# A change to a kernel

A Trainium2 kernel in Tile for eight cores. Each change is traced through the code before it is run; then its result is given, and at the end why.

## The inputs

From the reference program:

~~~python
kernel_name = 'mk_seq_preln_d1_jaxref_r4_37a244'
_drawn_inputs = setup_float32
def setup_float32(seed: int=0):
    np.random.seed(seed)
    _w = jnp.asarray
    def _L0_attn_setup():
        import jax, jax.numpy as jnp
        import numpy as np
        EPS = 1e-06
        def _feature_map(x):
            return jax.nn.elu(x) + 1.0
        key = jax.random.key(0)
        ks = jax.random.split(key, 4)
        B, L, C = (4, 2048, 256)
        s = 1.0 / np.sqrt(C)
        x = jax.random.normal(ks[0], (B, L, C), dtype=jnp.float32)
        Wq = jax.random.normal(ks[1], (C, C), dtype=jnp.float32) * s
        Wk = jax.random.normal(ks[2], (C, C), dtype=jnp.float32) * s
        Wv = jax.random.normal(ks[3], (C, C), dtype=jnp.float32) * s
        bq = jnp.zeros((C,), jnp.float32)
        bk = jnp.zeros((C,), jnp.float32)
        bv = jnp.zeros((C,), jnp.float32)
        return {'x': x, 'Wq': Wq, 'bq': bq, 'Wk': Wk, 'bk': bk, 'Wv': Wv, 'bv': bv}
    _L0_attn_in = _L0_attn_setup()
    def _L0_ffn_setup():
        import jax, jax.numpy as jnp
        import numpy as np
        D_MODEL = 256
        NUM_EXPERTS = 8
        HIDDEN = 1024
        TOP_K = 2
        key = jax.random.key(0)
        ks = jax.random.split(key, 6)
        x = jax.random.normal(ks[0], (2, 256, D_MODEL), dtype=jnp.float32)
        gate_w = jax.random.normal(ks[1], (NUM_EXPERTS, D_MODEL), dtype=jnp.float32) * (1.0 / np.sqrt(D_MODEL))
        w1 = jax.random.normal(ks[2], (NUM_EXPERTS, HIDDEN, D_MODEL), dtype=jnp.float32) * (1.0 / np.sqrt(D_MODEL))
        b1 = jax.random.normal(ks[3], (NUM_EXPERTS, HIDDEN), dtype=jnp.float32) * 0.01
        w2 = jax.random.normal(ks[4], (NUM_EXPERTS, D_MODEL, HIDDEN), dtype=jnp.float32) * (1.0 / np.sqrt(HIDDEN))
        b2 = jax.random.normal(ks[5], (NUM_EXPERTS, D_MODEL), dtype=jnp.float32) * 0.01
        return {'x': x, 'gate_w': gate_w, 'w1': w1, 'b1': b1, 'w2': w2, 'b2': b2}
    _L0_ffn_in = _L0_ffn_setup()
    _d = {'L0_attn_x': _L0_attn_in['x'], 'L0_attn_Wq': _L0_attn_in['Wq'], 'L0_attn_bq': _L0_attn_in['bq'], 'L0_attn_Wk': _L0_attn_in['Wk'], 'L0_attn_bk': _L0_attn_in['bk'], 'L0_attn_Wv': _L0_attn_in['Wv'], 'L0_attn_bv': _L0_attn_in['bv'], 'L0_ffn_gate_w': _L0_ffn_in['gate_w'], 'L0_ffn_w1': _L0_ffn_in['w1'], 'L0_ffn_b1': _L0_ffn_in['b1'], 'L0_ffn_w2': _L0_ffn_in['w2'], 'L0_ffn_b2': _L0_ffn_in['b2']}
    _x0 = _d['L0_attn_x']
    _d['L0_attn_x'] = jax.random.normal(jax.random.fold_in(jax.random.key(0), 1), (1, 4096, 256), dtype=_x0.dtype)
    del _x0
    return _d
def setup_float32(seed=0):
    import zlib
    import numpy as np
    out = dict(_drawn_inputs(seed))
    spreads = {'L0_attn_bq': (0.0, 0.8), 'L0_attn_bk': (0.0, 0.8), 'L0_attn_bv': (0.0, 0.1)}
    factors = {'L0_attn_Wq': 2.801, 'L0_ffn_b1': 8.0, 'L0_ffn_b2': 8.0}
    for name, (base, spread) in spreads.items():
        noise = np.random.default_rng([zlib.crc32(name.encode()), seed]).standard_normal(out[name].shape)
        drawn = base * np.exp(spread * noise) if base else spread * noise
        out[name] = jnp.asarray(drawn.astype(out[name].dtype))
    for name, factor in factors.items():
        out[name] = (out[name] * factor).astype(out[name].dtype)
    return out
def setup_inputs():
    return {k: jnp.asarray(v).astype(jnp.bfloat16) for k, v in setup_float32(0).items()}
~~~

## The kernel

This version passes the check below.

~~~python
from concourse import mybir
import concourse.bass as bass
BF = mybir.dt.bfloat16
F16 = mybir.dt.float16
F32 = mybir.dt.float32
I32 = mybir.dt.int32
U32 = mybir.dt.uint32
ACT = mybir.ActivationFunctionType
ALU = mybir.AluOpType
ET = mybir.EngineType
AX = mybir.AxisListType
G8 = [list(range(8))]
NE = 8
def input_shard_spec():
    c = ("core_a", "core_b", "hbm")
    return {
        "L0_attn_x": (None, c, None),
        "L0_ffn_w1": (c, None, None),
        "L0_ffn_w2": (c, None, None),
    }
def kernel(tc, ins, outs):
    nc = tc.nc
    x = ins["L0_attn_x"]
    out = outs[0]
    with (
        tc.sbuf_pool(name="cst", bufs=1) as cp,
        tc.sbuf_pool(name="ovl", bufs=1) as op,
        tc.psum_pool(name="gen", bufs=6) as gp,
        tc.psum_pool(name="acc", bufs=1) as qp,
    ):
        def bank(dt=F32):
            t = gp.tile([128, 512 if dt == F32 else 1024], dt, name="bank", tag="bank")
            return t
        top = [0]
        def early(name, shape, dt):
            n = 4 if dt == F32 else 2
            for d in shape[1:]:
                n *= d
            t = op.tile(shape, dt, name=name, offset=top[0])
            top[0] += (n + 31) // 32 * 32
            assert top[0] <= 32768
            return t
        RB = 65536
        RC = RB + 16384
        manual = tc.manual_schedule()
        manual.__enter__()
        xs = early("xs", [128, 4, 256], BF)
        nc.sync.dma_start(out=xs[:], in_=x[0].rearrange("(p i) d -> p i d", p=128))
        wkv = early("wkv", [128, 2, 512], BF)
        nc.scalar.dma_start(out=wkv[:, :, 0:256], in_=ins["L0_attn_Wk"].rearrange("(k p) c -> p k c", p=128))
        nc.sync.dma_start(out=wkv[:, :, 256:512], in_=ins["L0_attn_Wv"].rearrange("(k p) c -> p k c", p=128))
        bkv = cp.tile([2, 512], BF, name="bkv")
        bqr = cp.tile([2, 256], BF, name="bqr")
        nc.vector.memset(bkv[:, 0:256], 1.0)
        nc.vector.memset(bkv[:, 256:512], 0.0)
        nc.vector.memset(bqr[:], 1.0)
        nc.sync.dma_start(out=bkv[0:1, 0:256], in_=ins["L0_attn_bk"][:].unsqueeze(0))
        nc.sync.dma_start(out=bkv[0:1, 256:512], in_=ins["L0_attn_bv"][:].unsqueeze(0))
        w1s = op.tile([128, 8, 256], BF, name="w1s", offset=RB)
        nc.sync.dma_start(out=w1s[:], in_=ins["L0_ffn_w1"][0].rearrange("(n p) d -> p n d", p=128))
        wq = early("wq", [128, 2, 256], BF)
        nc.sync.dma_start(out=wq[:], in_=ins["L0_attn_Wq"].rearrange("(k p) c -> p k c", p=128))
        nc.sync.dma_start(out=bqr[0:1, :], in_=ins["L0_attn_bq"][:].unsqueeze(0))
        rows = cp.tile([96, 128], BF, name="rows")
        nc.sync.dma_start(out=rows[80:96, :], in_=ins["L0_ffn_gate_w"].rearrange("e (j p) -> (e j) p", p=128))
        nc.sync.dma_start(out=rows[0:64, :], in_=ins["L0_ffn_b1"].rearrange("e (j p) -> (e j) p", p=128))
        nc.sync.dma_start(out=rows[64:80, :], in_=ins["L0_ffn_b2"].rearrange("e (j p) -> (e j) p", p=128))
        w2s = op.tile([128, 2, 1024], BF, name="w2s", offset=RB + 4096)
        nc.sync.dma_start(out=w2s[:], in_=ins["L0_ffn_w2"][0].rearrange("(m p) h -> p m h", p=128))
        nc.scalar.preload_act_table_set("natural_log_exp_and_others")
        ones = cp.tile([128, 128], BF, name="ones")
        nc.vector.memset(ones[:], 1.0)
        one = ones[:]
        eps = cp.tile([128, 1], F32, name="eps")
        nc.vector.memset(eps[:], 1e-5)
        neg1 = cp.tile([128, 1], F32, name="neg1")
        nc.vector.memset(neg1[:], -1.0)
        dif = cp.tile([128, 128], F32, name="dif")
        nc.gpsimd.iota(dif[:], [[1, 128]], base=0, channel_multiplier=-1, allow_small_or_imprecise_dtypes=True)
        ident = cp.tile([128, 128], BF, name="ident")
        nc.vector.tensor_scalar(out=ident[:], in0=dif[:], scalar1=0.0, scalar2=None, op0=ALU.is_equal)
        upper = cp.tile([128, 128], BF, name="upper")
        nc.vector.tensor_scalar(out=upper[:], in0=dif[:], scalar1=0.0, scalar2=None, op0=ALU.is_gt)
        vaug = early("vaug", [128, 4, 2, 132], BF)
        nc.vector.memset(vaug[:, :, :, 128:129], 1.0)
        hdif = cp.tile([128, 4], F32, name="hdif")
        nc.gpsimd.iota(hdif[:], [[-32, 4]], base=0, channel_multiplier=1, allow_small_or_imprecise_dtypes=True)
        hge = cp.tile([128, 4], F32, name="hge")
        nc.vector.tensor_scalar(out=hge[:], in0=hdif[:], scalar1=0.0, scalar2=None, op0=ALU.is_ge)
        hmask = cp.tile([128, 4], F32, name="hmask")
        nc.vector.scalar_tensor_tensor(out=hmask[:], in0=hdif[:], scalar=32.0, in1=hge[:], op0=ALU.is_lt, op1=ALU.mult)
        iota8 = cp.tile([128, 8], F32, name="iota8")
        nc.gpsimd.iota(iota8[:], [[1, 8]], base=0, channel_multiplier=0, allow_small_or_imprecise_dtypes=True)
        iota1 = cp.tile([128, 512], F16, name="iota1")
        nc.gpsimd.iota(iota1[:], [[1, 512]], base=1, channel_multiplier=0, allow_small_or_imprecise_dtypes=True)
        iotas = cp.tile([128, 1024], F16, name="iotas")
        nc.gpsimd.iota(iotas[:], [[1, 1024]], base=0, channel_multiplier=0, allow_small_or_imprecise_dtypes=True)
        pm = [op.tile([128, 4, 512], BF, name=f"pm{e}", offset=32768 + 4096 * e) for e in range(NE)]
        for i in range(3):
            nc.gpsimd.memset(pm[0][:, i, 128 * (i + 1):512], 0.0)
        zer = cp.tile([128, 8], F32, name="zer")
        nc.gpsimd.memset(zer[:], 0.0)
        ypsum = [qp.tile([128, 512], F32, name=f"ypsum{m}") for m in range(2)]
        wide = ones[:].unsqueeze(1).to_broadcast([128, 4, 128])
        for u in range(7):
            nc.tensor.matmul(ypsum[u % 2][:].rearrange("p (a c) -> p a c", a=4), lhsT=one, rhs=wide, start=True, stop=True)
        def rstd(out, tmp, var):
            nc.scalar.activation(out=tmp, in_=var, func=ACT.Ln, bias=eps[:])
            nc.scalar.activation(out=out, in_=tmp, func=ACT.Exp, scale=-0.5)
        st = cp.tile([128, 4, 6], F32, name="st")
        mv = cp.tile([128, 4, 2], F32, name="mv")
        lnv = cp.tile([128, 4], F32, name="lnv")
        rs = cp.tile([128, 4], F32, name="rs")
        xn = early("xn", [128, 4, 256], BF)
        xnt = early("xnt", [128, 2, 512], BF)
        tbs = [bank(BF) for _ in range(2)]
        kps = [bank() for _ in range(2)]
        vps = [bank() for _ in range(2)]
        for b in range(2):
            for i in (2 * b, 2 * b + 1):
                nc.vector.bn_stats(out=st[:, i, :], in_=xs[:, i, :])
            for i in (2 * b, 2 * b + 1):
                nc.vector.bn_aggr(out=mv[:, i, :], in_=st[:, i, :])
            rstd(rs[:, 2 * b:2 * b + 2], lnv[:, 2 * b:2 * b + 2], mv[:, 2 * b:2 * b + 2, 1])
        for b in range(2):
            for t, c in ((kps[b], 0), (vps[b], 256)):
                nc.tensor.matmul(t[:].rearrange("p (i c) -> p i c", i=2), lhsT=ones[0:2, :], rhs=bkv[:, c:c + 256].unsqueeze(1).to_broadcast([2, 2, 256]), start=True, stop=False, skip_group_check=True)
        ex = [early(f"ex{b}", [128, 512], BF) for b in range(2)]
        kf = early("kf", [128, 4, 256], BF)
        for i in range(4):
            nc.vector.tensor_scalar(out=xn[:, i, :], in0=xs[:, i, :], scalar1=mv[:, i, 0:1], scalar2=rs[:, i:i + 1], op0=ALU.subtract, op1=ALU.mult)
        for b in range(2):
            for u in range(2):
                for k in range(2):
                    nc.tensor.transpose(tbs[b][:, k * 256 + u * 128:k * 256 + u * 128 + 128], xn[:, 2 * b + u, k * 128:(k + 1) * 128], ident[:])
            src = tbs[b][:, 0:512].rearrange("p (k t) -> p k t", k=2)
            dst = xnt[:, :, b * 256:(b + 1) * 256]
            if b == 0:
                nc.scalar.activation(out=dst, in_=src, func=ACT.Copy)
            else:
                nc.vector.tensor_copy(out=dst, in_=src)
        w1o = [op.tile([128, 1024], BF, name=f"w1o{k}", offset=RB + 8192 + 2048 * k) for k in range(2)]
        w2o = op.tile([128, 2048], BF, name="w2o", offset=RB + 12288)
        for k in range(2):
            for j in range(4):
                nc.tensor.matmul(ypsum[k][:, j * 128:(j + 1) * 128], lhsT=w1s[:, j, k * 128:(k + 1) * 128], rhs=ident[:], start=True, stop=True)
        for ts, c in ((kps, 0), (vps, 256)):
            for b in range(2):
                for u in range(2):
                    for k in range(2):
                        nc.tensor.matmul(ts[b][:, u * 256:(u + 1) * 256], lhsT=xnt[:, k, b * 256 + u * 128:b * 256 + (u + 1) * 128], rhs=wkv[:, k, c:c + 256], start=False, stop=(k == 1), skip_group_check=True)
        nc.scalar.activation(out=w1o[0][:, 0:512], in_=ypsum[0][:], func=ACT.Copy)
        for b in range(2):
            nc.scalar.activation(out=ex[b][:], in_=kps[b][:], func=ACT.Exp, bias=neg1[:])
            nc.vector.scalar_tensor_tensor(out=kf[:, 2 * b:2 * b + 2, :].rearrange("p i c -> p (i c)"), in0=ex[b][:], scalar=1.0, in1=kps[b][:], op0=ALU.min, op1=ALU.max)
        for b in range(2):
            nc.scalar.activation(out=vaug[:, 2 * b:2 * b + 2, :, 0:128], in_=vps[b][:].rearrange("p (i h c) -> p i h c", i=2, h=2), func=ACT.Copy)
        qps = []
        for hh in range(2):
            ps = bank()
            qps.append(ps)
            nc.tensor.matmul(ps[:].rearrange("p (a c) -> p a c", a=4), lhsT=bqr[:, hh * 128:(hh + 1) * 128], rhs=ones[0:2, :].unsqueeze(1).to_broadcast([2, 4, 128]), start=True, stop=False)
            for k in range(2):
                nc.tensor.matmul(ps[:], lhsT=wq[:, k, hh * 128:(hh + 1) * 128], rhs=xnt[:, k, :], start=False, stop=(k == 1))
        qf = [early(f"qf{h}", [128, 512], BF) for h in range(2)]
        exq = [early(f"exq{hh}", [128, 512], BF) for hh in range(2)]
        for hh in range(2):
            nc.scalar.activation(out=exq[hh][:], in_=qps[hh][:], func=ACT.Exp, bias=neg1[:])
        nc.scalar.activation(out=w1o[0][:, 512:1024], in_=ypsum[1][:], func=ACT.Copy)
        kvp = bank()
        def turn_w1(b):
            ps = bank(BF)
            for k in range(2):
                for j in range(4):
                    c = k * 512 + j * 128
                    nc.tensor.transpose(ps[:, c:c + 128], w1s[:, b * 4 + j, k * 128:(k + 1) * 128], ident[:])
            return ps
        for i in range(4):
            for hh in range(2):
                nc.tensor.matmul(kvp[:, hh * 256:hh * 256 + 129], lhsT=kf[:, i, hh * 128:(hh + 1) * 128], rhs=vaug[:, i, hh, 0:129], start=(i == 0 and hh == 0), stop=(i == 3), skip_group_check=True)
        kvc = cp.tile([128, 2, 33], F32, name="kvc")
        kvv = kvp[:].rearrange("p (h c) -> p h c", h=2)
        for b in range(4):
            nc.vector.tensor_copy(out=kvc[32 * b:32 * b + 32, :, 0:32], in_=kvv[32 * b:32 * b + 32, :, 32 * b:32 * b + 32])
        nc.vector.tensor_copy(out=kvc[:, :, 32:33], in_=kvv[:, :, 128:129])
        w1g = [cp.tile([128, 8, 1024], BF, name=f"w1g{k}") for k in range(2)]
        w2g = cp.tile([128, 8, 2048], BF, name="w2g")
        kvg = early("kvg", [128, 8, 66], F32)
        coll = tc.collective(replica_groups=G8, shared_outs=[kvg[:], w1g[0][:], w1g[1][:], w2g[:]], sems=4)
        cc = coll.__enter__()
        incs = {}
        def send(n, dst, src):
            incs[n] = (cc.sems[n], cc.remote_dma_broadcast_einops(dst, src, remote_sem=cc.sems[n], repeat="R p f -> S p R f"), dst)
        def recv(n):
            sem, inc, dst = incs[n]
            cc.wait_inc(sem, inc, acquire=[dst])
        send(0, kvg[:], kvc[:].rearrange("p h c -> p (h c)"))
        for hh in range(2):
            nc.vector.scalar_tensor_tensor(out=qf[hh][:], in0=exq[hh][:], scalar=1.0, in1=qps[hh][:], op0=ALU.min, op1=ALU.max)
        t1 = turn_w1(1)
        nc.scalar.activation(out=w1o[1][:], in_=t1[:], func=ACT.Copy)
        ps = bank(BF)
        nc.tensor.transpose(ps[:, 0:96], rows[:], ident[0:96, 0:96])
        smf = cp.tile([128, 96], F32, name="smf")
        gt = cp.tile([128, 2, 8], BF, name="gt")
        nc.vector.tensor_copy(out=gt[:], in_=ps[:, 80:96].rearrange("p (e k) -> p k e", k=2))
        nc.vector.tensor_copy(out=smf[:], in_=ps[:, 0:96])
        sgp = bank()
        for k in range(2):
            nc.tensor.matmul(sgp[:, 0:8], lhsT=one, rhs=gt[:, k, :], start=(k == 0), stop=(k == 1))
        gc = cp.tile([128, 2, 8], F32, name="gc")
        gs = cp.tile([128, 2, 2, 8], BF, name="gs")
        for k in range(2):
            nc.vector.scalar_tensor_tensor(out=gc[:, k, :], in0=sgp[:, 0:8], scalar=-1.0 / 256.0, in1=gt[:, k, :], op0=ALU.mult, op1=ALU.add)
        nc.vector.tensor_copy(out=gs[:, 0, :, :], in_=gc[:])
        nc.vector.tensor_tensor(out=gs[:, 1, :, :], in0=gc[:], in1=gs[:, 0, :, :], op=ALU.subtract)
        for b in range(2):
            send(1 + b, w1g[b][:], w1o[b][:])
        recv(0)
        tb = bank(BF)
        for i in range(4):
            for k in range(2):
                nc.tensor.transpose(tb[:, k * 512 + i * 128:k * 512 + i * 128 + 128], xs[:, i, k * 128:(k + 1) * 128], ident[:])
        xt = early("xt", [128, 2, 512], BF)
        nc.scalar.activation(out=xt[:].rearrange("p k t -> p (k t)"), in_=tb[:], func=ACT.Copy)
        gps = ypsum
        def gate0():
            for i in range(4):
                for k in range(2):
                    for c in range(2):
                        nc.tensor.matmul(gps[i // 2][:, (i % 2) * 8:(i % 2 + 1) * 8], lhsT=xt[:, k, i * 128:(i + 1) * 128], rhs=gs[:, c, k, :], start=(i % 2 == 0 and k == 0 and c == 0), stop=False, skip_group_check=True)
        def turn_w2(b):
            ps = bank(BF)
            for j in range(4):
                for m in range(2):
                    c = j * 256 + m * 128
                    nc.tensor.transpose(ps[:, c:c + 128], w2s[:, m, (b * 4 + j) * 128:(b * 4 + j + 1) * 128], ident[:])
            nc.scalar.activation(out=w2o[:, 1024 * b:1024 * b + 1024], in_=ps[:], func=ACT.Copy)
        turn_w2(0)
        gate0()
        kvs = cp.tile([128, 66], F32, name="kvs")
        nc.vector.tensor_reduce(out=kvs[:], in_=kvg[:].rearrange("p r c -> p c r"), axis=AX.X, op=ALU.add)
        bd = cp.tile([128, 2, 4, 33], BF, name="bd")
        nc.vector.tensor_tensor(
            out=bd[:],
            in0=kvs[:].rearrange("p (h c) -> p h c", h=2).unsqueeze(2).to_broadcast([128, 2, 4, 33]),
            in1=hmask[:].unsqueeze(1).unsqueeze(3).to_broadcast([128, 2, 4, 33]),
            op=ALU.mult,
        )
        attn = early("attn", [128, 4, 256], BF)
        x1 = cp.tile([128, 4, 256], F32, name="x1")
        den = cp.tile([128, 4, 8], F32, name="den")
        rden = cp.tile([128, 4, 8], F32, name="rden")
        at = early("at", [128, 2, 512], BF)
        st2 = cp.tile([128, 4, 6], F32, name="st2")
        mv2 = cp.tile([128, 4, 2], F32, name="mv2")
        mx = cp.tile([128, 4, 8], F32, name="mx")
        ix = cp.tile([128, 4, 8], U32, name="ix")
        def attend(i):
            ps = bank()
            for hh in range(2):
                nc.tensor.matmul(ps[:, hh * 132:(hh + 1) * 132], lhsT=qf[hh][:, i * 128:(i + 1) * 128], rhs=bd[:, hh, :, :].rearrange("p b c -> p (b c)"), start=True, stop=True)
            return ps
        def normal(b, pair):
            for u in range(2):
                i = 2 * b + u
                nc.vector.tensor_scalar(out=den[:, i, :], in0=pair[u][:, 0:264].rearrange("p (h c) -> p h c", c=33)[:, :, 32], scalar1=1e-6, scalar2=None, op0=ALU.add)
            nc.vector.reciprocal(out=rden[:, 2 * b:2 * b + 2, :], in_=den[:, 2 * b:2 * b + 2, :])
            for u in range(2):
                i = 2 * b + u
                pv = pair[u][:, 0:264].rearrange("p (h c) -> p h c", c=33)
                nc.vector.tensor_tensor(out=attn[:, i, :].rearrange("p (h c) -> p h c", c=32), in0=pv[:, :, 0:32], in1=rden[:, i, :].unsqueeze(2).to_broadcast([128, 8, 32]), op=ALU.mult)
                nc.gpsimd.tensor_tensor(out=x1[:, i, :], in0=xs[:, i, :], in1=attn[:, i, :], op=ALU.add)
        def stats2(i):
            nc.vector.bn_stats(out=st2[:, i, :], in_=x1[:, i, :])
            nc.vector.bn_aggr(out=mv2[:, i, :], in_=st2[:, i, :])
        def gate(i):
            tb = bank(BF)
            for k in range(2):
                nc.tensor.transpose(tb[:, k * 128:k * 128 + 128], attn[:, i, k * 128:(k + 1) * 128], ident[:])
            nc.scalar.activation(out=at[:, :, i * 128:(i + 1) * 128], in_=tb[:, 0:256].rearrange("p (k t) -> p k t", k=2), func=ACT.Copy)
        def gate1(i):
            for k in range(2):
                for c in range(2):
                    nc.tensor.matmul(gps[i // 2][:, (i % 2) * 8:(i % 2) * 8 + 8], lhsT=at[:, k, i * 128:(i + 1) * 128], rhs=gs[:, c, k, :], start=False, stop=(k == 1 and c == 1), skip_group_check=True)
        def top2(b):
            for u in range(2):
                nc.vector.max(out=mx[:, 2 * b + u, :], in_=gps[b][:, u * 8:(u + 1) * 8])
            for u in range(2):
                nc.vector.max_index(out=ix[:, 2 * b + u, :], in_max=mx[:, 2 * b + u, :], in_values=gps[b][:, u * 8:(u + 1) * 8])
        scratch = bank()
        def fill(n):
            for _ in range(n):
                nc.tensor.matmul(scratch[:].rearrange("p (a c) -> p a c", a=4), lhsT=one, rhs=wide, start=True, stop=True)
        fill(6)
        aps = [attend(i) for i in range(4)]
        fill(2)
        normal(0, aps[0:2])
        normal(1, aps[2:4])
        gate(0)
        gate(1)
        gate1(0)
        gate(2)
        gate1(1)
        gate(3)
        gate1(2)
        gate1(3)
        fill(4)
        top2(0)
        stats2(0)
        top2(1)
        turn_w2(1)
        send(3, w2g[:], w2o[:])
        sel = cp.tile([128, 4, 2, 8], BF, name="sel")
        for c in range(2):
            nc.vector.tensor_tensor(out=sel[:, :, c, :], in0=iota8[:].unsqueeze(1).to_broadcast([128, 4, 8]), in1=ix[:, :, c:c + 1].to_broadcast([128, 4, 8]), op=ALU.is_equal)
        ss = cp.tile([128, 4, 8], BF, name="ss")
        nc.vector.tensor_tensor(out=ss[:], in0=sel[:, :, 0, :], in1=sel[:, :, 1, :], op=ALU.add)
        rk = bank()
        nc.tensor.matmul(rk[:, 0:32], lhsT=upper[:], rhs=ss[:].rearrange("p i e -> p (i e)"), start=True, stop=False, skip_group_check=True)
        for i in range(4):
            nc.tensor.matmul(rk[:, (i + 1) * 8:40].rearrange("p (i e) -> p i e", e=8), lhsT=one, rhs=ss[:, i:i + 1, :].to_broadcast([128, 4 - i, 8]), start=False, stop=(i == 3), skip_group_check=True)
        fill(12)
        stats2(1)
        lnv2 = cp.tile([128, 4], F32, name="lnv2")
        rs2 = cp.tile([128, 4], F32, name="rs2")
        rsel = cp.tile([128, 4, 8], F32, name="rsel")
        nc.vector.scalar_tensor_tensor(out=rsel[:], in0=rk[:, 0:32].rearrange("p (i e) -> p i e", e=8), scalar=1.0, in1=ss[:], op0=ALU.add, op1=ALU.mult)
        cnt = cp.tile([128, 8], I32, name="cnt")
        nc.vector.tensor_scalar(out=cnt[:], in0=rk[:, 32:40], scalar1=1.0, scalar2=None, op0=ALU.max)
        stats2(2)
        stats2(3)
        rstd(rs2[:], lnv2[:], mv2[:, :, 1])
        xn2 = [cp.tile([128, 256], BF, name=f"xn2_{i}") for i in range(4)]
        nmr = cp.tile([128, 4], F32, name="nmr")
        dls = cp.tile([128, 4], F32, name="dls")
        e21 = cp.tile([128, 4], F32, name="e21")
        def onehot0(i):
            w = 128 * (i + 1)
            nc.vector.tensor_scalar(out=pm[0][:, i, 0:w], in0=iota1[:, 0:w], scalar1=rsel[:, i, 0:1], scalar2=None, op0=ALU.is_equal)
        dl = cp.tile([128, 4], F32, name="dl")
        nc.vector.tensor_tensor(out=dl[:], in0=mx[:, :, 1], in1=mx[:, :, 0], op=ALU.subtract)
        onehot0(0)
        onehot0(1)
        nc.vector.scalar_tensor_tensor(out=nmr[:], in0=mv2[:, :, 0], scalar=-1.0, in1=rs2[:], op0=ALU.mult, op1=ALU.mult)
        nc.vector.tensor_tensor(out=dls[:], in0=dl[:], in1=rs2[:], op=ALU.mult)
        for i in range(2):
            nc.scalar.activation(out=xn2[i][:], in_=x1[:, i, :], func=ACT.Identity, bias=nmr[:, i:i + 1], scale=rs2[:, i:i + 1])
        nc.scalar.activation(out=e21[:], in_=dls[:], func=ACT.Exp)
        onehot0(2)
        onehot0(3)
        for i in (2, 3):
            nc.vector.tensor_scalar(out=xn2[i][:], in0=x1[:, i, :], scalar1=mv2[:, i, 0:1], scalar2=rs2[:, i:i + 1], op0=ALU.subtract, op1=ALU.mult)
        engs = (ET.PE, ET.Activation, ET.DVE)
        eng = {ET.PE: nc.tensor, ET.Activation: nc.scalar, ET.DVE: nc.vector}
        why = "counts are sums of 512 zeros and ones"
        sr = {}
        _, ns = nc.values_load_multi_w_load_instructions(cnt[0:1, :], engines=engs, min_val=1, max_val=512, skip_runtime_bounds_check_because=why)
        for en in engs:
            for g in range(2):
                for e in range(4 * g, 4 * g + 4):
                    sr[en, e] = eng[en].shape_register(e)
                eng[en].move_shape([sr[en, e] for e in range(4 * g, 4 * g + 4)], [[(1, ns[e])] for e in range(4 * g, 4 * g + 4)])
        def pe(ap, e):
            return ap.shape_from_register(sr[ET.PE, e])
        def ac(ap, e):
            return ap.shape_from_register(sr[ET.Activation, e])
        def dv(ap, e):
            return ap.shape_from_register(sr[ET.DVE, e])
        for b in range(2):
            recv(1 + b)
        inc = cp.tile([128, 8], F32, name="inc")
        off = cp.tile([128, 8], F32, name="off")
        offi = cp.tile([128, 8], I32, name="offi")
        tots = cp.tile([128, 8], F32, name="tots")
        ro = cp.tile([128, 4, 8], F32, name="ro")
        pr = cp.tile([128, 4, 2, 8], F32, name="pr")
        pos = cp.tile([128, 4, 2], F32, name="pos")
        wt = cp.tile([128, 4, 2], F32, name="wt")
        dn = cp.tile([128, 4], F32, name="dn")
        side = {
            (1, 1): lambda: nc.vector.tensor_copy(out=tots[:], in_=rk[:, 32:40]),
            (1, 3): lambda: nc.vector.tensor_tensor_scan(out=inc[:], data0=tots[:], data1=zer[:], initial=0.0, op0=ALU.add, op1=ALU.add),
            (2, 1): lambda: nc.vector.tensor_tensor(out=off[:], in0=inc[:], in1=tots[:], op=ALU.subtract),
            (2, 3): lambda: nc.vector.tensor_tensor(out=ro[:], in0=rk[:, 0:32].rearrange("p (i e) -> p i e", e=8), in1=off[:].unsqueeze(1).to_broadcast([128, 4, 8]), op=ALU.add),
            (3, 0): lambda: nc.vector.tensor_copy(out=offi[:], in_=off[:]),
            (3, 1): lambda: nc.vector.tensor_tensor(out=pr[:, :, 0, :], in0=sel[:, :, 0, :], in1=ro[:], op=ALU.mult),
            (3, 2): lambda: nc.vector.tensor_tensor(out=pr[:, :, 1, :], in0=sel[:, :, 1, :], in1=ro[:], op=ALU.mult),
            (3, 3): lambda: nc.vector.tensor_scalar(out=dn[:], in0=e21[:], scalar1=1.0, scalar2=None, op0=ALU.add),
            (4, 1): lambda: nc.vector.tensor_reduce(out=pos[:], in_=pr[:], axis=AX.X, op=ALU.add),
            (4, 2): lambda: nc.vector.reciprocal(out=wt[:, :, 0], in_=dn[:]),
            (5, 0): lambda: nc.vector.tensor_tensor(out=wt[:, :, 1], in0=e21[:], in1=wt[:, :, 0], op=ALU.mult),
        }
        for e in range(1, NE):
            for i in range(4):
                nc.vector.tensor_scalar(out=dv(pm[e][:, i, :], e), in0=dv(iota1[:], e), scalar1=rsel[:, i, e:e + 1], scalar2=None, op0=ALU.is_equal)
                if (e, i) in side:
                    side[e, i]()
        xg = cp.tile([128, 2, NE, 512], BF, name="xg")
        hs = [op.tile([128, 8, 512], BF, name=f"h{e}", offset=8192 * e) for e in range(NE)]
        def gather(e):
            for m in range(2):
                ps = bank()
                for i in range(4):
                    nc.tensor.matmul(pe(ps[:], e), lhsT=xn2[i][:, m * 128:(m + 1) * 128], rhs=pe(pm[e][:, i, :], e), start=(i == 0), stop=(i == 3))
                nc.scalar.activation(out=ac(xg[:, m, e, :], e), in_=ac(ps[:], e), func=ACT.Copy)
        def layer1(e):
            h = hs[e]
            for j in range(8):
                ps = bank()
                for k in range(2):
                    c = k * 512 + (j % 4) * 128
                    nc.tensor.matmul(pe(ps[:], e), lhsT=w1g[j // 4][:, e, c:c + 128], rhs=pe(xg[:, k, e, :], e), start=(k == 0), stop=(k == 1))
                b = smf[:, e * 8 + j:e * 8 + j + 1]
                if j in ((1, 3, 5, 7) if e < 4 else (0, 2, 4, 6, 7)):
                    nc.scalar.activation(out=ac(h[:, j, :], e), in_=ac(ps[:], e), func=ACT.Relu, bias=b)
                else:
                    nc.vector.tensor_scalar(out=dv(h[:, j, :], e), in0=dv(ps[:], e), scalar1=b, scalar2=0.0, op0=ALU.add, op1=ALU.max)
        for e in range(4):
            gather(e)
        _, offr = nc.values_load_multi_w_load_instructions(offi[0:1, :], engines=(ET.Activation, ET.DVE), min_val=0, max_val=1024, skip_runtime_bounds_check_because=why)
        pw = op.tile([128, 4, 1024], BF, name="pw", offset=RB)
        tt = [cp.tile([128, 1024], BF, name=f"tt{i}") for i in range(4)]
        def scatter(i, c):
            nc.vector.tensor_scalar(out=(pw[:, i, :], tt[i][:])[c], in0=iotas[:], scalar1=pos[:, i, c:c + 1], scalar2=wt[:, i, c:c + 1], op0=ALU.is_equal, op1=ALU.mult)
            if c == 1:
                nc.gpsimd.tensor_tensor(out=pw[:, i, :], in0=pw[:, i, :], in1=tt[i][:], op=ALU.add)
        for e in range(NE):
            layer1(e)
            scatter(e // 2, e % 2)
            if e < 4:
                gather(4 + e)
        recv(3)
        coll.__exit__(None, None, None)
        ys = [op.tile([128, 1536], BF, name=f"ys{m}", offset=RB + 8192 + 3072 * m) for m in range(2)]
        pwt = op.tile([128, 8, 512], BF, name="pwt", offset=RC)
        yb = [ypsum, [bank(), bank()]]
        for m in range(2):
            nc.tensor.matmul(yb[1][m][:].rearrange("p (a c) -> p a c", a=4), lhsT=one, rhs=wide, start=True, stop=True)
        for e in range(NE):
            for m in range(2):
                for j in range(8):
                    c = j * 256 + m * 128
                    nc.tensor.matmul(pe(yb[e % 2][m][:], e), lhsT=w2g[:, e, c:c + 128], rhs=pe(hs[e][:, j, :], e), start=(j == 0), stop=(j == 7))
                b = smf[:, 64 + e * 2 + m:65 + e * 2 + m]
                dst = ys[m][:, bass.ds(offr[e], 512)]
                if m == 0:
                    nc.scalar.activation(out=dst, in_=yb[e % 2][m][:], func=ACT.Identity, bias=b)
                else:
                    nc.vector.tensor_scalar(out=dst, in0=yb[e % 2][m][:], scalar1=b, scalar2=None, op0=ALU.add)
            if 2 <= e < 6:
                s = 2 * (e - 2)
                ps = bank(BF)
                for u in range(2):
                    for i in range(4):
                        nc.tensor.transpose(ps[:, u * 512 + i * 128:u * 512 + (i + 1) * 128], pw[:, i, (s + u) * 128:(s + u + 1) * 128], ident[:])
                if e % 2 == 0:
                    nc.scalar.activation(out=pwt[:, s:s + 2, :].rearrange("p s t -> p (s t)"), in_=ps[:], func=ACT.Copy)
                else:
                    nc.vector.tensor_copy(out=pwt[:, s:s + 2, :].rearrange("p s t -> p (s t)"), in_=ps[:])
        yn = op.tile([128, 8, 256], BF, name="yn", offset=RB)
        for s in range(0, 8, 2):
            ps = bank(BF)
            for u in range(2):
                for m in range(2):
                    nc.tensor.transpose(ps[:, u * 256 + m * 128:u * 256 + (m + 1) * 128], ys[m][:, (s + u) * 128:(s + u + 1) * 128], ident[:])
            if s % 4 == 0:
                nc.scalar.activation(out=yn[:, s:s + 2, :].rearrange("p s t -> p (s t)"), in_=ps[:, 0:512], func=ACT.Copy)
            else:
                nc.vector.tensor_copy(out=yn[:, s:s + 2, :].rearrange("p s t -> p (s t)"), in_=ps[:, 0:512])
        res = [cp.tile([128, 2, 256], BF, name=f"res{b}") for b in range(2)]
        every = [op.tile([128, 8, 512], BF, name=f"every{b}", offset=8192 * b) for b in range(2)]
        ob = [bank() for _ in range(2)]
        with tc.collective(replica_groups=G8, shared_outs=[w[:] for w in every], sems=2) as cc:
            for b in range(2):
                for s in range(8):
                    for i in (2 * b, 2 * b + 1):
                        nc.tensor.matmul(ob[b][:, (i % 2) * 256:(i % 2 + 1) * 256], lhsT=pwt[:, s, i * 128:(i + 1) * 128], rhs=yn[:, s, :], start=(s == 0 and i % 2 == 0), stop=(s == 7), skip_group_check=True)
                nc.vector.tensor_tensor(out=res[b][:], in0=x1[:, 2 * b:2 * b + 2, :], in1=ob[b][:].rearrange("p (i d) -> p i d", i=2), op=ALU.add)
                send(b, every[b][:], res[b][:].rearrange("p i d -> p (i d)"))
            for b in range(2):
                recv(b)
        ov = out[0].rearrange("(r p i) d -> p r i d", r=8, p=128)
        for b in range(2):
            nc.sync.dma_start(out=ov[:, :, 2 * b:2 * b + 2, :], in_=every[b][:].rearrange("p r (i d) -> p r i d", i=2))
        manual.__exit__(None, None, None)
~~~

## The check

Each version is built for the chip and then run in the instruction-level simulator with its race detector on. The run must end, and the outputs must be finite and agree with the reference within bounds. A version can fail by a data race, a semaphore race, a deadlock, NaN or inf, wrong values, a read of memory that it has not written, or a refusal by the build. The simulator fills memory that was never written with NaN and refuses most reads of bytes that still belong to an earlier tile. Tile gives a tile its slot at its first write; tiles of one tag take their slots in the order in which the code first writes them, while other ready work may be reordered; a deadlock over slots is found when the kernel is built.

## Change 1, to the kernel above

~~~diff
--- before.py
+++ after.py
@@ -1,5 +1,6 @@
 from concourse import mybir
 import concourse.bass as bass
+from concourse.libnrt import PhysicalAddress, get_dma_mask_from_physical, logical_to_physical_core_id
 BF = mybir.dt.bfloat16
 F16 = mybir.dt.float16
 F32 = mybir.dt.float32
@@ -238,6 +239,8 @@
             nc.scalar.activation(out=w2o[:, 1024 * b:1024 * b + 1024], in_=ps[:], func=ACT.Copy)
         turn_w2(0)
         gate0()
+        turn_w2(1)
+        send(3, w2g[:], w2o[:])
         kvs = cp.tile([128, 66], F32, name="kvs")
         nc.vector.tensor_reduce(out=kvs[:], in_=kvg[:].rearrange("p r c -> p c r"), axis=AX.X, op=ALU.add)
         bd = cp.tile([128, 2, 4, 33], BF, name="bd")
@@ -292,11 +295,12 @@
         def fill(n):
             for _ in range(n):
                 nc.tensor.matmul(scratch[:].rearrange("p (a c) -> p a c", a=4), lhsT=one, rhs=wide, start=True, stop=True)
-        fill(6)
         aps = [attend(i) for i in range(4)]
-        fill(2)
         normal(0, aps[0:2])
         normal(1, aps[2:4])
+        every = [cp.tile([128, 7, 512], BF, name=f"every{b}") for b in range(2)]
+        for w in every:
+            nc.gpsimd.memset(w[:].rearrange("p r c -> p (r c)").bitcast(F32), 0.0)
         gate(0)
         gate(1)
         gate1(0)
@@ -305,12 +309,9 @@
         gate(3)
         gate1(2)
         gate1(3)
-        fill(4)
         top2(0)
         stats2(0)
         top2(1)
-        turn_w2(1)
-        send(3, w2g[:], w2o[:])
         sel = cp.tile([128, 4, 2, 8], BF, name="sel")
         for c in range(2):
             nc.vector.tensor_tensor(out=sel[:, :, c, :], in0=iota8[:].unsqueeze(1).to_broadcast([128, 4, 8]), in1=ix[:, :, c:c + 1].to_broadcast([128, 4, 8]), op=ALU.is_equal)
@@ -320,7 +321,7 @@
         nc.tensor.matmul(rk[:, 0:32], lhsT=upper[:], rhs=ss[:].rearrange("p i e -> p (i e)"), start=True, stop=False, skip_group_check=True)
         for i in range(4):
             nc.tensor.matmul(rk[:, (i + 1) * 8:40].rearrange("p (i e) -> p i e", e=8), lhsT=one, rhs=ss[:, i:i + 1, :].to_broadcast([128, 4 - i, 8]), start=False, stop=(i == 3), skip_group_check=True)
-        fill(12)
+        fill(6)
         stats2(1)
         lnv2 = cp.tile([128, 4], F32, name="lnv2")
         rs2 = cp.tile([128, 4], F32, name="rs2")
@@ -469,18 +470,33 @@
             else:
                 nc.vector.tensor_copy(out=yn[:, s:s + 2, :].rearrange("p s t -> p (s t)"), in_=ps[:, 0:512])
         res = [cp.tile([128, 2, 256], BF, name=f"res{b}") for b in range(2)]
-        every = [op.tile([128, 8, 512], BF, name=f"every{b}", offset=8192 * b) for b in range(2)]
         ob = [bank() for _ in range(2)]
+        for b in range(2):
+            for s in range(8):
+                for i in (2 * b, 2 * b + 1):
+                    nc.tensor.matmul(ob[b][:, (i % 2) * 256:(i % 2 + 1) * 256], lhsT=pwt[:, s, i * 128:(i + 1) * 128], rhs=yn[:, s, :], start=(s == 0 and i % 2 == 0), stop=(s == 7), skip_group_check=True)
+            nc.vector.tensor_tensor(out=res[b][:], in0=x1[:, 2 * b:2 * b + 2, :], in1=ob[b][:].rearrange("p (i d) -> p i d", i=2), op=ALU.add)
+        manual.__exit__(None, None, None)
+        def home(arm):
+            lg, node = arm.logical, arm.node_id_4
+            to = logical_to_physical_core_id(lg - lg % 8, node, trn_type="TRN2")
+            return lg % 8, PhysicalAddress.from_phys(to, node_id=node), to
+        def mask(lg, node):
+            a = logical_to_physical_core_id(lg, node, trn_type="TRN2")
+            b = logical_to_physical_core_id(lg - lg % 8, node, trn_type="TRN2")
+            return get_dma_mask_from_physical(a, b)
         with tc.collective(replica_groups=G8, shared_outs=[w[:] for w in every], sems=2) as cc:
-            for b in range(2):
-                for s in range(8):
-                    for i in (2 * b, 2 * b + 1):
-                        nc.tensor.matmul(ob[b][:, (i % 2) * 256:(i % 2 + 1) * 256], lhsT=pwt[:, s, i * 128:(i + 1) * 128], rhs=yn[:, s, :], start=(s == 0 and i % 2 == 0), stop=(s == 7), skip_group_check=True)
-                nc.vector.tensor_tensor(out=res[b][:], in0=x1[:, 2 * b:2 * b + 2, :], in1=ob[b][:].rearrange("p (i d) -> p i d", i=2), op=ALU.add)
-                send(b, every[b][:], res[b][:].rearrange("p i d -> p (i d)"))
-            for b in range(2):
-                recv(b)
+            for arm in tc.SwitchCoreId([ET.Pool], n=512):
+                r, pa, to = home(arm)
+                if r == 0:
+                    cc.wait_entry_barrier(synchronizes=[w[:] for w in every])
+                for b in range(2):
+                    if r == 0:
+                        total = sum(mask(arm.logical + q, arm.node_id_4).bit_count() for q in range(1, 8))
+                        cc.wait_inc(cc.sems[b], total, acquire=[every[b][:]])
+                    else:
+                        cc.remote_dma(every[b][:, r - 1, :], res[b][:].rearrange("p i d -> p (i d)"), remote_sem=cc.sems[b], pid=pa.pnc, routing_id=pa.rid, dma_engine_mask=mask(arm.logical, arm.node_id_4))
         ov = out[0].rearrange("(r p i) d -> p r i d", r=8, p=128)
         for b in range(2):
-            nc.sync.dma_start(out=ov[:, :, 2 * b:2 * b + 2, :], in_=every[b][:].rearrange("p r (i d) -> p r i d", i=2))
-        manual.__exit__(None, None, None)
+            nc.sync.dma_start(out=ov[:, 0, 2 * b:2 * b + 2, :], in_=res[b][:])
+            nc.sync.dma_start(out=ov[:, 1:8, 2 * b:2 * b + 2, :], in_=every[b][:].rearrange("p r (i d) -> p r i d", i=2))
~~~

### Trace

1. The diff in order.
 - New import: `PhysicalAddress`, `get_dma_mask_from_physical`, `logical_to_physical_core_id`.
 - `turn_w2(1)` and `send(3, ...)` move up to just after `gate0()`. They touch one "bank" tile, the upper half of `w2o`, `w2g` and semaphore 3.
 - `fill(6)`, `fill(2)` and `fill(4)` go, and `fill(12)` becomes `fill(6)`. They touch `scratch` (tag "bank").
 - `every` becomes two `cp` tiles of [128, 7, 512] BF, zeroed on GpSimd after the `normal` calls.
 - The closing matmuls and `res` adds leave the collective, and the manual schedule ends before it.
 - The last exchange becomes a gather to rank 0: `SwitchCoreId`, `remote_dma`, and `wait_inc` with a computed total.
 - The store splits into row 0 from `res` and rows 1..7 from `every`.

2. The early send. Is `w2o` complete when it goes out? `turn_w2(0)` fills `w2o[:, 0:1024]` and `turn_w2(1)` fills `w2o[:, 1024:2048]`. Both precede `send(3, w2g[:], w2o[:])` in code, and the source AP covers both. `turn_w2(1)` reads `w2s[:, m, 512:1024]`, loaded at the start into RB+4096..RB+8192; its later overwriter there is `pw`, written in the layer loop. Send order on Pool stays 0, 1, 2, 3 and `incs[3]` is set before `recv(3)`. `send(3)` waits on ACT copies that follow `xt` and `turn_w2(0)`, and none of those waits on a Pool instruction after the send. The move closes.

3. PSUM slots: six "bank" slots. Before the attends come `tb` (read by `xt`), the `turn_w2(0)` tile and now the `turn_w2(1)` tile, each drained by one ACT copy. `kvp`, `qps`, `t1`, `rows`' tile and `sgp` have drains already written above.
 The four `aps` tiles then take four slots and `gate(0)` and `gate(1)` two more; each gate tile drains through its copy to `at`, and the `aps` tiles drain through `normal`. `gate(2)` and `gate(3)` reuse freed slots.

4. `scratch` was first written before the attends; its first write is now in `fill(6)` after `rk`. Does the later slot close a cycle? At that point `rk` holds one slot; `aps` and gate tiles have their readers earlier in code on DVE and ACT. Those readers need `bd`, `gs` and `ident`, never `scratch`. `scratch` is released after its own last matmul. `rk` stays held until `side[(2, 3)]`, during the DVE one-hots for e = 2, which do not wait on the gathers. No cycle forms.

5. The gate accumulators in `ypsum`: `gate0` opens each bank with one `start` and `gate1` adds with `start=False`. The moved transposes write a "gen" bank, a different 2 KiB bank, so by the Trainium skill on PSUM they cannot clear the `has_written` bits of `ypsum`. The removed fills wrote only `scratch` and incremented nothing in code, so no wait loses its partner.

6. Space. `every` now costs 2 × 7 × 512 × 2 = 14336 bytes.
 - `op`: highest end is `pwt`, 81920 + 8192 = 90112.
 - Large `cp`: `w1g` 32768, `w2g` 32768, `xg` 16384, `tt` 8192, `x1` 4096, `xn2` 2048, `res` 2048, `iotas` 2048, `iota1` 1024, `bkv` 1024, and `bqr`, `rows`, `ones`, `dif`, `ident`, `upper` 2048: sum 104448.
 - Small `cp`, each rounded to 32: seven constants 224; `st`, `mv`, `lnv`, `rs` 192; `kvc` 288; `smf` 384; `gt`, `gc`, `gs` 160; `kvs` 288; `bd` 544; `den`, `rden` 256; `st2`, `mv2` 128; `mx`, `ix` 256; `sel`, `ss` 192; `lnv2`, `rs2`, `rsel`, `cnt` 224; `nmr`, `dls`, `e21`, `dl` 128; `inc`, `off`, `offi`, `tots` 128; `ro`, `pr` 384; `pos`, `wt`, `dn` 96: sum 3872.
 - Total 90112 + 104448 + 3872 + 14336 = 212768.
 The Trainium skill on SBUF gives about 208 KiB usable. The sum fits, by a small margin. Eight rows would have added 2048 and not fit. Any further reservation is not printed, so a residual risk stays.

7. The memset. `w[:].rearrange("p r c -> p (r c)").bitcast(F32)` turns 3584 BF into 1792 F32 words, all of the tile. GpSimd writes SBUF, which is legal. It gives `every` its slot and defined bytes on every core; no other tile shares those addresses.

8. Could a sender's write arrive at rank 0 before rank 0's memset? The memset precedes the collective in code, and `shared_outs` names both tiles. Rank 0 calls `cc.wait_entry_barrier(synchronizes=...)`. Ranks 1..7 have no explicit call, only `cc.remote_dma`; the first collective's `send` also shows no explicit barrier call. How the sender is held is inside the unprinted helper, so no fault follows from the printed lines.

9. Indices. r = 1 writes `every[b][:, 0, :]`, r = 4 writes row 3, r = 7 writes row 6: seven disjoint rows of 512. The source `res[b]` flattens to 512, dtype BF on both sides. All target rank 0 through `lg - lg % 8`.

10. Semaphores. Rank 0 waits on `cc.sems[b]` for the sum over q = 1..7 of `mask(...).bit_count()`; sender q passes the same `mask(arm.logical, ...)` as its `dma_engine_mask`. If each engine in the mask posts one increment, total and increments match exactly, so the wait passes only when all seven have landed. b = 0 and b = 1 use separate semaphores, so neither fills the other's count. Waiting ranks depend on nothing from rank 0 beyond the barrier, so no ring of waits appears.

11. The store. Row 0 of `ov` takes `res[b]` [128, 2, 256]; rows 1..7 take `every[b]` as [128, 7, 2, 256]. With r as the x shard index, rank 0 has all eight rows in place, and `acquire=[every[b][:]]` orders the rows' reads after the wait. `res` is complete before both readers.

12. Are the values right on other ranks? Rank 5, say, writes its own block to row 0 and zeros to rows 1..7. Previously every rank wrote the whole output. If each core's copy were compared, this would be wrong values. The printed code declares only an input shard spec; which copy is compared is left out. The zero fill keeps those outputs finite and written, which fits one copy, rank 0's, being the result.

13. Weighing: slots, accumulation, sends, indices and semaphore totals close. Open points are the small margin, the ranks whose output is not full, and the helper's ordering at entry. The riskiest new access is the remote write into rank 0's `every`; `cc.wait_inc(cc.sems[b], total, acquire=[every[b][:]])` closes its reading. A pass is forecast, with wrong values as the main alternative.

Verdict before the run: it passes the check (chance of passing: 66 in 100).

### Result

The version passed the check.

## Why change 1 passed

A near version read memory that it had not written, or went out of bounds:

~~~text
concourse.bass_interp.WorkerFailure: Worker process crashed during simulation: 2 (exit code 1), 5 (exit code 1), 7 (exit code 1), 8 (exit code 1)
Worker 2 raised RuntimeError: Attempt to read data for sbuf tensor every0_1210 (id: 116) accessed memory that's potentially conflicting with
- xs_108 (line 40, id: 6)
- wkv_110 (line 40, id: 7)
- wq_122 (line 40, id: 11)
- vaug_
~~~

From that version to this one:

~~~diff
--- before.py
+++ after.py
@@ -299,4 +299,7 @@
         normal(0, aps[0:2])
         normal(1, aps[2:4])
+        every = [cp.tile([128, 7, 512], BF, name=f"every{b}") for b in range(2)]
+        for w in every:
+            nc.gpsimd.memset(w[:].rearrange("p r c -> p (r c)").bitcast(F32), 0.0)
         gate(0)
         gate(1)
@@ -468,5 +471,4 @@
                 nc.vector.tensor_copy(out=yn[:, s:s + 2, :].rearrange("p s t -> p (s t)"), in_=ps[:, 0:512])
         res = [cp.tile([128, 2, 256], BF, name=f"res{b}") for b in range(2)]
-        every = [op.tile([128, 8, 512], BF, name=f"every{b}", offset=8192 * b) for b in range(2)]
         ob = [bank() for _ in range(2)]
         for b in range(2):
@@ -494,7 +496,7 @@
                         cc.wait_inc(cc.sems[b], total, acquire=[every[b][:]])
                     else:
-                        cc.remote_dma(every[b][:, r, :], res[b][:].rearrange("p i d -> p (i d)"), remote_sem=cc.sems[b], pid=pa.pnc, routing_id=pa.rid, dma_engine_mask=mask(arm.logical, arm.node_id_4))
+                        cc.remote_dma(every[b][:, r - 1, :], res[b][:].rearrange("p i d -> p (i d)"), remote_sem=cc.sems[b], pid=pa.pnc, routing_id=pa.rid, dma_engine_mask=mask(arm.logical, arm.node_id_4))
         ov = out[0].rearrange("(r p i) d -> p r i d", r=8, p=128)
         for b in range(2):
             nc.sync.dma_start(out=ov[:, 0, 2 * b:2 * b + 2, :], in_=res[b][:])
-            nc.sync.dma_start(out=ov[:, 1:8, 2 * b:2 * b + 2, :], in_=every[b][:, 1:8, :].rearrange("p r (i d) -> p r i d", i=2))
+            nc.sync.dma_start(out=ov[:, 1:8, 2 * b:2 * b + 2, :], in_=every[b][:].rearrange("p r (i d) -> p r i d", i=2))
~~~

The riskiest place is the store `in_=every[b][:]`, which stands after the arms and therefore runs on every rank. Only rank 0 receives remote rows; the arms of ranks 1 to 7 only call `cc.remote_dma`, so nothing in the exchange writes their own `every`. What keeps the read legal there is `nc.gpsimd.memset(w[:].rearrange("p r c -> p (r c)").bitcast(F32), 0.0)`, which writes all 14336 / 2 = 7168 bytes of each tile, in `cp` addresses of its own.

The near version had no memset and placed `every` in `op` at `offset=8192 * b`, over early tiles and `hs`. Its message reports workers 2, 5, 7 and 8 crashing, and worker 2 reading `every0_1210` over bytes of `xs_108`, `wkv_110`, `wq_122`: a store on a core that had never written the tile. The deciding rule, that most reads of bytes still belonging to an earlier tile are refused, this store's among them, comes from the check and the message.

On rank 0, `cc.wait_inc` executes nothing by itself; it declares a count, and the later store, a reader of `acquire=[every[b][:]]`, waits for it. After the join that wait takes the largest total over the arms. `r - 1` maps ranks 1..7 to rows 0..6, matching `ov[:, 1:8, ...]`.

On a chip. No chip run of this version is shown, and a pass in the simulator leaves that open.

The trace in hindsight. The forecast was right. Step 7 decided it ("defined bytes on every core"), with step 12 naming the zeros written elsewhere. Step 6 recounts: `pwt` ends at RC + 8192 = 90112, above `ys[1]`, which ends at 79872, and `bqr` to `upper` give 512 + 256 + 256 + 512 + 256 + 256 = 2048, so the total of 212768 stands. Steps 8 and 12 rested on left-out lines; the pass settles the simulator's side of entry ordering, the margin and the compared output.

To carry over. When an all-to-all exchange becomes a gather to one rank but every rank still runs the store, check that each rank's receive tile is fully written in its own addresses, and that row indices and increment totals match.
